# Second layer norm and expert gate: gate logits taken from raw rows with centred gate weights, normed rows moved to the scalar engine

A Trainium2 kernel in raw Bass, reviewed for correctness before it was run.

## The reference

~~~python
import numpy as np
import jax
import jax.numpy as jnp
def _softmax(x, axis=-1):
    return jax.nn.softmax(x, axis=axis)
def _gelu(x):
    return jax.nn.gelu(x, approximate=True)
def _silu(x):
    return jax.nn.silu(x)
def _sigmoid(x):
    return jax.nn.sigmoid(x)
def _layernorm(x, axis=-1, eps=1e-05):
    m = jnp.mean(x, axis=axis, keepdims=True)
    v = jnp.var(x, axis=axis, keepdims=True)
    return (x - m) / jnp.sqrt(v + eps)
def _scatter_add(tgt, idx, src, axis=0):
    return tgt.at[idx].add(src)
def _segment_sum(src, seg, n):
    return jax.ops.segment_sum(src, seg, n)
kernel_name = 'mk_gps_d1_gnn_r16_01db31'
def setup_inputs(seed: int=0):
    np.random.seed(seed)
    _w = jnp.asarray
    def _rec_inputs():
        import jax
        import jax.numpy as jnp
        _gk = jax.random.key(seed)
        x = -0.0003713 + 1 * jax.random.normal(jax.random.fold_in(_gk, 1), (3125, 256), jnp.float32)
        _s = jax.random.randint(jax.random.fold_in(_gk, 2), (25000,), 0, 3125, jnp.int32)
        _d = jax.random.randint(jax.random.fold_in(_gk, 3), (25000,), 0, 3125, jnp.int32)
        _loop = jnp.arange(3125, dtype=jnp.int32)
        src = jnp.concatenate([_s, _d, _loop])
        dst = jnp.concatenate([_d, _s, _loop])
        _o = jnp.argsort(dst, stable=True)
        src = src[_o]
        dst = dst[_o]
        edge_weight = jax.random.uniform(jax.random.fold_in(_gk, 12), (53125,), jnp.float32, 0.0, 0.999999)
        return (x, src, dst, edge_weight)
    x, src, dst, edge_weight = _rec_inputs()
    def _L0_gnn_setup():
        import jax, jax.numpy as jnp
        import numpy as np
        N_NODES = 3125
        key = jax.random.key(seed)
        k1, k2, k3, k4, k5 = jax.random.split(key, 5)
        x = jax.random.normal(k1, (N_NODES, 256), dtype=jnp.float32)
        edge_row = jax.random.randint(k2, (50000,), 0, N_NODES, dtype=jnp.int32)
        edge_col = jax.random.randint(k3, (50000,), 0, N_NODES, dtype=jnp.int32)
        edge_val = jax.random.uniform(k4, (50000,), dtype=jnp.float32)
        W = jax.random.normal(k5, (256, 256), dtype=jnp.float32) * 0.0625
        b = jnp.zeros((256,), dtype=jnp.float32)
        return {'x': x, 'edge_row': edge_row, 'edge_col': edge_col, 'edge_val': edge_val, 'W': W, 'b': b}
    _L0_gnn_all = _L0_gnn_setup()
    _L0_gnn_in = {k: v for k, v in _L0_gnn_all.items() if k in ('W', 'b')}
    del _L0_gnn_all
    def _L0_mix_setup():
        import jax, jax.numpy as jnp
        import numpy as np
        NHEAD = 8
        ATT_EPS = 1e-06
        LN_EPS = 1e-05
        def _layernorm(x, g, b):
            mu = jnp.mean(x, axis=-1, keepdims=True)
            var = jnp.mean(jnp.square(x - mu), axis=-1, keepdims=True)
            return (x - mu) * jax.lax.rsqrt(var + LN_EPS) * g + b
        key = jax.random.key(seed)
        ks = jax.random.split(key, 7)
        N, L, C = (4, 1024, 256)
        s = 1.0 / np.sqrt(C)
        return {'x': jax.random.normal(ks[0], (N, L, C), jnp.float32), 'Wq': jax.random.normal(ks[1], (C, C), jnp.float32) * s, 'Wk': jax.random.normal(ks[2], (C, C), jnp.float32) * s, 'Wv': jax.random.normal(ks[3], (C, C), jnp.float32) * s, 'Wm': jax.random.normal(ks[4], (C, C), jnp.float32) * s, 'W1': jax.random.normal(ks[5], (2 * C, 2 * C), jnp.float32) * (1.0 / np.sqrt(2 * C)), 'W2': jax.random.normal(ks[6], (2 * C, C), jnp.float32) * (1.0 / np.sqrt(2 * C)), 'g1': jnp.ones((C,), jnp.float32), 'b1': jnp.zeros((C,), jnp.float32), 'g2': jnp.ones((C,), jnp.float32), 'b2': jnp.zeros((C,), jnp.float32)}
    _L0_mix_all = _L0_mix_setup()
    _L0_mix_in = {k: v for k, v in _L0_mix_all.items() if k in ('Wq', 'Wk', 'Wv', 'Wm', 'W1', 'W2', 'g1', 'b1', 'g2', 'b2')}
    del _L0_mix_all
    def _L0_ffn_setup():
        import jax, jax.numpy as jnp
        import numpy as np
        D_MODEL = 256
        N_EXPERTS = 16
        HIDDEN = 512
        SCALE = 0.02
        key = jax.random.key(seed)
        ks = jax.random.split(key, 5)
        x = jax.random.normal(ks[0], (4, 512, D_MODEL), dtype=jnp.float32)
        gate_w = jax.random.normal(ks[1], (D_MODEL, N_EXPERTS), dtype=jnp.float32) * SCALE
        gate_b = jnp.zeros((N_EXPERTS,), dtype=jnp.float32)
        w1 = jax.random.normal(ks[2], (N_EXPERTS, D_MODEL, HIDDEN), dtype=jnp.float32) * SCALE
        w2 = jax.random.normal(ks[3], (N_EXPERTS, D_MODEL, HIDDEN), dtype=jnp.float32) * SCALE
        w3 = jax.random.normal(ks[4], (N_EXPERTS, HIDDEN, D_MODEL), dtype=jnp.float32) * SCALE
        return {'x': x, 'gate_w': gate_w, 'gate_b': gate_b, 'w1': w1, 'w2': w2, 'w3': w3}
    _L0_ffn_all = _L0_ffn_setup()
    _L0_ffn_in = {k: v for k, v in _L0_ffn_all.items() if k in ('gate_w', 'gate_b', 'w1', 'w2', 'w3')}
    del _L0_ffn_all
    return {'x': x, 'src': src, 'dst': dst, 'edge_weight': edge_weight, 'L0_gnn_W': _L0_gnn_in['W'], 'L0_gnn_b': _L0_gnn_in['b'], 'L0_mix_Wq': _L0_mix_in['Wq'], 'L0_mix_Wk': _L0_mix_in['Wk'], 'L0_mix_Wv': _L0_mix_in['Wv'], 'L0_mix_Wm': _L0_mix_in['Wm'], 'L0_mix_W1': _L0_mix_in['W1'], 'L0_mix_W2': _L0_mix_in['W2'], 'L0_mix_g1': _L0_mix_in['g1'], 'L0_mix_b1': _L0_mix_in['b1'], 'L0_mix_g2': _L0_mix_in['g2'], 'L0_mix_b2': _L0_mix_in['b2'], 'L0_ffn_gate_w': _L0_ffn_in['gate_w'], 'L0_ffn_gate_b': _L0_ffn_in['gate_b'], 'L0_ffn_w1': _L0_ffn_in['w1'], 'L0_ffn_w2': _L0_ffn_in['w2'], 'L0_ffn_w3': _L0_ffn_in['w3']}
def reference(x, src, dst, edge_weight, L0_gnn_W, L0_gnn_b, L0_mix_Wq, L0_mix_Wk, L0_mix_Wv, L0_mix_Wm, L0_mix_W1, L0_mix_W2, L0_mix_g1, L0_mix_b1, L0_mix_g2, L0_mix_b2, L0_ffn_gate_w, L0_ffn_gate_b, L0_ffn_w1, L0_ffn_w2, L0_ffn_w3):
    import jax
    import jax.numpy as jnp
    def _L0_gnn_ref(x, edge_row, edge_col, edge_val, W, b):
        import jax, jax.numpy as jnp
        import numpy as np
        N_NODES = 3125
        msgs = edge_val[:, None] * x[edge_col]
        agg = jax.ops.segment_sum(msgs, edge_row, num_segments=N_NODES)
        return jnp.einsum('nf,of->no', agg, W) + b
    def _L0_mix_ref(x, Wq, Wk, Wv, Wm, W1, W2, g1, b1, g2, b2):
        import jax, jax.numpy as jnp
        import numpy as np
        NHEAD = 8
        ATT_EPS = 1e-06
        LN_EPS = 1e-05
        def _layernorm(x, g, b):
            mu = jnp.mean(x, axis=-1, keepdims=True)
            var = jnp.mean(jnp.square(x - mu), axis=-1, keepdims=True)
            return (x - mu) * jax.lax.rsqrt(var + LN_EPS) * g + b
        N, L, C = x.shape
        H = NHEAD
        D = C // H
        q = (x @ Wq).reshape(N, L, H, D)
        k = (x @ Wk).reshape(N, L, H, D)
        v = (x @ Wv).reshape(N, L, H, D)
        Q = jax.nn.elu(q) + 1.0
        K = jax.nn.elu(k) + 1.0
        v = v / L
        KV = jnp.einsum('nshd,nshv->nhdv', K, v)
        Z = 1.0 / (jnp.einsum('nlhd,nhd->nlh', Q, K.sum(axis=1)) + ATT_EPS)
        msg = jnp.einsum('nlhd,nhdv,nlh->nlhv', Q, KV, Z) * L
        msg = msg.reshape(N, L, C) @ Wm
        msg = _layernorm(msg, g1, b1)
        h = jnp.concatenate([x, msg], axis=-1) @ W1
        h = jax.nn.relu(h) @ W2
        msg = _layernorm(h, g2, b2)
        return x + msg
    def _L0_ffn_ref(x, gate_w, gate_b, w1, w2, w3):
        import jax, jax.numpy as jnp
        import numpy as np
        D_MODEL = 256
        N_EXPERTS = 16
        HIDDEN = 512
        SCALE = 0.02
        n_experts = w1.shape[0]
        logits = jnp.einsum('bsd,de->bse', x, gate_w) + gate_b
        probs = jax.nn.softmax(logits, axis=-1)
        top_probs, top_idx = jax.lax.top_k(probs, 2)
        top_probs = top_probs / jnp.sum(top_probs, axis=-1, keepdims=True)
        dispatch = jnp.sum(jax.nn.one_hot(top_idx, n_experts, dtype=x.dtype) * top_probs[..., None], axis=-2)
        h1 = jnp.einsum('bsd,edh->bseh', x, w1)
        h2 = jnp.einsum('bsd,edh->bseh', x, w2)
        hidden = jax.nn.silu(h1) * h2
        expert_out = jnp.einsum('bseh,eho->bseo', hidden, w3)
        return jnp.einsum('bseo,bse->bso', expert_out, dispatch)
    xn = _layernorm(x, axis=-1)
    x = x + _L0_gnn_ref(xn, src, dst, edge_weight, L0_gnn_W, L0_gnn_b) + _L0_mix_ref(xn[None], L0_mix_Wq, L0_mix_Wk, L0_mix_Wv, L0_mix_Wm, L0_mix_W1, L0_mix_W2, L0_mix_g1, L0_mix_b1, L0_mix_g2, L0_mix_b2)[0]
    x = x + _L0_ffn_ref(_layernorm(x, axis=-1)[None], L0_ffn_gate_w, L0_ffn_gate_b, L0_ffn_w1, L0_ffn_w2, L0_ffn_w3)[0]
    return x
_drawn_inputs = setup_inputs
def setup_inputs(seed=0):
    import zlib
    import numpy as np
    out = dict(_drawn_inputs(seed))
    spreads = {'L0_gnn_b': (0.0, 0.1),
     'L0_mix_g1': (1.0, 0.2),
     'L0_mix_b1': (0.0, 0.382),
     'L0_mix_g2': (1.0, 0.2),
     'L0_mix_b2': (0.0, 0.1),
     'L0_ffn_gate_b': (0.0, 0.8)}
    factors = {'L0_ffn_gate_w': 8.0, 'L0_ffn_w1': 8.0, 'L0_ffn_w2': 8.0, 'L0_ffn_w3': 8.0}
    for name, (base, spread) in spreads.items():
        noise = np.random.default_rng([zlib.crc32(name.encode()), seed]).standard_normal(out[name].shape)
        drawn = base * np.exp(spread * noise) if base else spread * noise
        out[name] = jnp.asarray(drawn.astype(out[name].dtype))
    for name, factor in factors.items():
        out[name] = (out[name] * factor).astype(out[name].dtype)
    return out
~~~

## The kernel before

This version passed the check below.

Parts that the change does not touch are left out, as marked.

~~~python
import math
from contextlib import ExitStack
import concourse.bass as bass
from concourse import mybir
ALU = mybir.AluOpType
ACT = mybir.ActivationFunctionType
F32 = mybir.dt.float32
BF16 = mybir.dt.bfloat16
F16 = mybir.dt.float16
I32 = mybir.dt.int32
U32 = mybir.dt.uint32
AX = mybir.AxisListType.X
DVE = (mybir.EngineType.DVE,)
PE = (mybir.EngineType.PE,)
SP = (mybir.EngineType.SP,)
P = 128
U = 5
LN_EPS = 1e-5
ATT_EPS = 1e-6
HEADS = 8
def gps_layer(nc, x, src, dst, edge_weight, gnn_W, gnn_b, Wq, Wk, Wv, Wm, W1, W2, g1, b1, g2, b2,
              gate_w, gate_b, ew1, ew2, ew3, out):
    N, C = x.shape
    KC = C // P
    NT = -(-N // P)
    LAST = N - (NT - 1) * P
    TURNS = NT // U
    E = src.shape[0]
    NG = 13
    COLS = -(-E // P)
    GE = COLS // NG
    GT = GE
    LAST_ROW = E - (P - 1) * COLS
    BINS = NT
    CROSS = BINS - 1
    STEPS = GT + CROSS
    FIELDS = 5
    MID = 2048
    CH = 8
    CHUNKS = GE // CH
    GC = 4
    EVEN = P - 16
    ROUND = LAST // 16 * 16
    YS = 4
    BATCH = 8
    HOTS = 2 * BATCH
    PAIRS = CROSS // 2
    EVICTS = GT + PAIRS
    RING = 4
    UNITS = GT // 2 + PAIRS
    HID = W1.shape[1]
    HC = HID // P
    NE = gate_w.shape[1]
    EH = ew1.shape[2]
    EHC = EH // P
    ETILES = (2 * N + NE * (P - 1)) // P
    HD = C // HEADS
    HPC = P // HD
    WS = 4
# ... lines 60 to 62 left out
    y_rows = nc.dram_tensor("y_rows", [N, C], F32).ap()
    n3_rows = nc.dram_tensor("n3_rows", [N, C], F32).ap()
    chosen_rows = nc.dram_tensor("chosen_rows", [(2 * NT + ETILES) * P, C], F32).ap()
    with ExitStack() as ctx:
        def sb(name, shape, dt=F32):
            return ctx.enter_context(nc.sbuf_tensor(name, shape, dt))
        def sem(name):
            return ctx.enter_context(nc.semaphore(name))
# ... lines 71 to 95 left out
        XK = sb("XK", [P, KC, C])
        keys_sum = sb("keys_sum", [P, C])
        KV = sb("KV", [P, KC, P + 1])
        KVd = sb("KVd", [P, KC, P + HPC])
        slot_twice = sb("slot_twice", [P, 2, 2, NT, 2], BF16)
        tile_twice = sb("tile_twice", [P, 2, NT, 2], BF16)
        iota_b = sb("iota_b", [P, P], BF16)
        token = sb("token", [P, NT])
        owner = sb("owner", [1, ETILES], I32)
        first_owner = sb("first_owner", [1, WS], I32)
        tiny = sb("tiny", [P, 8, 32])
        epsc = sb("epsc", [P, 1])
        x_stat = sb("x_stat", [P, NT, 8])
        x_root = sb("x_root", [P, 2, NT])
        stat = sb("stat", [P, 2, 2, 11])
        q_neg, q_elu = wky[:, 0, :], wky[:, 1, :]
        tok = wv[:, :, :]
        feat = sb("feat", [P, KC, 2 * P])
        relu_h = sb("relu_h", [P, HC, 2 * P])
        first_use = sb("first_use", [P, CROSS * P])
        assert CROSS == 3 * BATCH and 5 * COLS <= CROSS * P
        edge_i = first_use[:, 0:2 * COLS].bitcast(I32).rearrange("p (a c) -> p a c", a=2)
        edge_part = first_use[:, 2 * COLS:4 * COLS].bitcast(I32).rearrange("p (a c) -> p a c", a=2)
        weight_in = first_use[:, 4 * COLS:5 * COLS]
        cross_hots = first_use[:, :].rearrange("p (b c) -> p b c", c=P)
        pieces = sb("pieces", [P, COLS // 2, FIELDS, 2], F16)
        piece = [pieces[:, :, f, :] for f in range(FIELDS)]
# ... lines 123 to 161 left out
        at = [0]
        def ring(width, slots_=U, start=None):
            if start is not None:
                at[0] = start
            a = arena[:, at[0]:at[0] + slots_ * width].rearrange("p (s c) -> p s c", c=width)
            at[0] += slots_ * width
            return a
        y_ring = w1[:, :, :].rearrange("p k n -> p (k n)").rearrange("p (s c) -> p s c", c=C)
        keys_of, k_neg = w2[:, :, :], wm[:, :, :]
        assert at[0] <= 2 * GT * C
        n3 = ring(C, NT, NT * C)
        n3T = ring(C, 8)
        logitsT = [first_use[0:NE, h * 4 * P:(h + 1) * 4 * P] for h in range(2)]
        assert at[0] <= 2 * GT * C
        e_xT = ring(C, 2, 0)
        e_act = ring(EH, 2)
        e_hid = ring(EH, 2)
        e_y = ring(C, WS)
        e_space = xnT[:, :, :].rearrange("p k n -> p (k n)")
        slot_size = 2 * KC * EH + EHC * C
        e_slots = [arena[:, at[0] + s * slot_size:at[0] + (s + 1) * slot_size] for s in range(WS - 1)] + [e_space[:, 0:slot_size]]
        e_w1, e_w2, e_w3 = ([a[:, b:b + n] for a in e_slots]
                            for b, n in ((0, KC * EH), (KC * EH, KC * EH), (2 * KC * EH, EHC * C)))
        e_end = at[0] + (WS - 1) * slot_size
        e_x = e_space[:, slot_size:slot_size + WS * C].rearrange("p (s c) -> p s c", c=C)
# ... lines 187 to 206 left out
        psum = ctx.enter_context(nc.psum_tensor("psum", [P, 8 * 512], F32))
# ... lines 208 to 222 left out
        hot_ready, act_hot_ready, met, evicted = sem("hot_ready"), sem("act_hot_ready"), sem("met"), sem("evicted")
        scaled = sem("scaled")
        cross_hot_ready, d_root = sem("cross_hot_ready"), sem("d_root")
        list_kept, list_turned, listT_kept, list_picked, picks_kept = (
            sem("list_kept"), sem("list_turned"), sem("listT_kept"), sem("list_picked"), sem("picks_kept"))
        gathered = [[sem(f"gathered{h}_{q}") for q in range(GT // GC)] for h in range(2)]
        slot_hot_ready = sem("slot_hot_ready")
        d_q, d_exp, d_elu, d_att, d_msg = sem("d_q"), sem("d_exp"), sem("d_elu"), sem("d_att"), sem("d_msg")
        d_msgT, d_msgT_kept, d_merged, d_n1 = sem("d_msgT"), sem("d_msgT_kept"), sem("d_merged"), sem("d_n1")
        d_n1T, d_n1T_kept, d_hidden, d_relu, d_down, d_down_read = (
            sem("d_n1T"), sem("d_n1T_kept"), sem("d_hidden"), sem("d_relu"), sem("d_down"), sem("d_down_read"))
        d_var, d_std = [sem(f"d_var{n}") for n in range(2)], [sem(f"d_std{n}") for n in range(2)]
        n3_ready, n3_stored, n3_turned, n3T_kept, gated, gate_made, gate_kept = sem("n3_ready"), sem("n3_stored"), sem("n3_turned"), sem("n3T_kept"), sem("gated"), sem("gate_made"), sem("gate_kept")
        logits_read, gap_ready, exp_ready, choice_counts, choice_prefix, slots_ready = sem("logits_read"), sem("gap_ready"), sem("exp_ready"), sem("choice_counts"), sem("choice_prefix"), sem("slots_ready")
        etiles_made, row_numbers, tile_numbers = sem("etiles_made"), sem("row_numbers"), sem("tile_numbers")
        places_made, tokens_summed, tokens_ready = sem("places_made"), sem("tokens_summed"), sem("tokens_ready")
        e_weights = [sem(f"e_weights{s}") for s in range(WS)]
        e_rows = [sem(f"e_rows{s}") for s in range(WS)]
        e_turned, e_feat, e_h1, e_h2, e_silu, e_hidden, e_out, e_out_sb = (
            sem("e_turned"), sem("e_feat"), sem("e_h1"), sem("e_h2"), sem("e_silu"), sem("e_hidden"), sem("e_out"), sem("e_out_sb"))
        e_saved = [sem(f"e_saved{s}") for s in range(WS)]
        chosen_back, out_ready, out_written = [sem(f"chosen_back{i}") for i in range(TURNS)], sem("out_ready"), sem("out_written")
        def pair_of(i):
            return list(range(2 * i, min(2 * i + 2, NT)))
        def edges_of(a, g, k=None):
            first = g * GE + (0 if k is None else k * CH)
# ... lines 249 to 260 left out
        def _(sp):
            def load_x(i):
                if i < TURNS - 1:
                    sp.dma_start(agg[:, i * U:(i + 1) * U, :], x_tiles[:, i * U:(i + 1) * U, :]).then_inc(x_loaded[i], 16)
                else:
                    sp.dma_start(agg[:, NT - U:NT - 1, :], x_tiles[:, NT - U:NT - 1, :]).then_inc(x_loaded[i], 16)
                    sp.wait_ge(zero_pad, 1)
                    sp.dma_start(agg[0:LAST, NT - 1, :], x[(NT - 1) * P:N, :]).then_inc(x_loaded[i], 16)
            chunks = "(k p) n -> p k n"
            load_x(0)
# ... lines 271 to 274 left out
            for a, b in ((edge_i[:, 0, :], src), (edge_i[:, 1, :], dst), (weight_in[:, :], edge_weight)):
                for first, end in ((0, EVEN), (EVEN, P - 1)):
                    sp.dma_start(a[first:end, :], b[first * COLS:end * COLS].rearrange("(p c) -> p c", c=COLS)).then_inc(edges_loaded, 16)
                sp.dma_start(a[P - 1:P, 0:LAST_ROW], b[(P - 1) * COLS:E].rearrange("(p c) -> p c", p=1)).then_inc(edges_loaded, 16)
            for a, b in ((bias_row[:, 0, :], b2), (bias_row[:, 1, :], gnn_b)):
                sp.dma_start(a, b.rearrange("(a c) -> a c", a=1).to_broadcast([P, C])).then_inc(biases_loaded, 16)
            for a, b in ((wky[:, :, 0:C], Wk), (wv[:, :, :], Wv)):
                sp.dma_start(a, b.rearrange(chunks, p=P)).then_inc(first_weights, 16)
# ... lines 283 to 299 left out
            for i in range(TURNS):
                sp.wait_ge(n3_ready, (i + 1) * U)
                if i < TURNS - 1:
                    sp.dma_start(n3_tiles[:, i * U:(i + 1) * U, :], n3[:, i * U:(i + 1) * U, :]).then_inc(n3_stored, 16)
                else:
                    sp.dma_start(n3_tiles[:, i * U:NT - 1, :], n3[:, i * U:NT - 1, :]).then_inc(n3_stored, 16)
                    for first, end in ((0, ROUND), (ROUND, LAST)):
                        sp.dma_start(n3_rows[(NT - 1) * P + first:(NT - 1) * P + end, :], n3[first:end, NT - 1, :]).then_inc(n3_stored, 16)
            def e_owner(its):
                return nc.values_load(its, engines=SP, min_val=0, max_val=NE - 1,
# ... lines 310 to 316 left out
            sp.wait_ge(slots_ready, 1)
            sp.wait_ge(n3_stored, 16 * TURNS + 32)
            for s in range(WS):
                if s == WS - 1:
# ... lines 321 to 336 left out
            for i in range(TURNS):
                both = backs[i]
                whole = U if i < TURNS - 1 else U - 1
                sp.dma_start(both[:, :, 0:whole, :], chosen[:, :, i * U:i * U + whole, :]).then_inc(chosen_back[i], 16)
                if whole < U:
                    for first, end in ((0, ROUND), (ROUND, LAST)):
                        sp.dma_start(both[first:end, :, whole, :], chosen[first:end, :, NT - 1, :]).then_inc(chosen_back[i], 16)
            out_tiles = out[0:(NT - 1) * P, :].rearrange("(t p) c -> p t c", p=P)
            for i in range(TURNS):
                sp.wait_ge(out_ready, i + 1)
                if i < TURNS - 1:
                    sp.dma_start(out_tiles[:, i * U:(i + 1) * U, :], agg[:, i * U:(i + 1) * U, :]).then_inc(out_written, 16)
                else:
                    sp.dma_start(out_tiles[:, i * U:NT - 1, :], agg[:, i * U:NT - 1, :]).then_inc(out_written, 16)
                    for first, end in ((0, ROUND), (ROUND, LAST)):
                        sp.dma_start(out[(NT - 1) * P + first:(NT - 1) * P + end, :], agg[first:end, NT - 1, :]).then_inc(out_written, 16)
            sp.wait_ge(out_written, 16 * (TURNS + 2))
        @block.scalar
        def _(act):
            act.sem_inc(e_silu, 2)
            act.wait_ge(consts_ready, 1)
            def x_roots(i):
                own = slice(i % TURNS * U, (i % TURNS + 1) * U)
                act.wait_ge(var_ready, i + 1)
                act.activation(x_root[:, 0, own], x_stat[:, own, 7], ACT.Sqrt, bias=epsc[:, 0:1]).then_inc(std_ready, 1)
            def cross_hot(g, b):
                act.wait_ge(picks_kept, g + 1)
# ... lines 364 to 368 left out
                act.drain()
                act.activation(cross_hots[:, its, :], cross_hots[:, its, :], ACT.Relu, scale=-1.0, bias=1.0).then_inc(cross_hot_ready, 1)
            def own_hot(g, t):
                first = (g * GT + t) % HOTS
# ... lines 373 to 385 left out
            def keep_list(g):
                act.wait_ge(list_turned, g + 1)
                act.activation(listT[:, :], turned_list, ACT.Copy).then_inc(listT_kept, 1)
            def keep_turned(t):
                act.wait_ge(xn_turned, t + 1)
                act.activation(xnT[:, :, t * P:(t + 1) * P], bank[t % 3][:, 0:C].rearrange("p (k c) -> p k c", k=KC), ACT.Copy)\
                    .then_inc(xnT_kept, 1)
            def keep_y(t):
                act.wait_ge(y_made, t + 1)
                if t >= 2 * YS and t % YS == 0:
                    act.wait_ge(y_stored[(t // YS) % 2], 16 * (t // (2 * YS)))
                act.activation(y_ring[:, t % (2 * YS), :], bank[3 + t % 2][:, 0:C], ACT.Copy).then_inc(y_kept, 1)
            y_tiles = y_rows[0:(NT - 1) * P, :].rearrange("(t p) c -> p t c", p=P)
            def store_y(i):
# ... lines 400 to 406 left out
            def exp_keys(t):
# ... lines 408 to 411 left out
                act.drain()
                act.activation(k_neg[:, t % KC, :], k_neg[:, t % KC, :], ACT.Exp, scale=-1.0).then_inc(k_exp, 1)
            x_roots(0)
            x_roots(1)
            act.wait_ge(gnn_turned, 1)
            act.activation(wky[:, :, C:2 * C], bank[6][:, :].rearrange("p (k n) -> p k n", k=KC), ACT.Copy).then_inc(gnnT_ready, 1)
            for t in range(NT + 2):
                if t < NT:
# ... lines 420 to 431 left out
            def query_exp(i):
# ... lines 433 to 435 left out
                act.drain()
                act.activation(q_neg[:, 0:w], q_neg[:, 0:w], ACT.Exp, scale=-1.0).then_inc(d_exp, 1)
            def message_turned(i):
                act.wait_ge(d_msgT, i + 1)
                w = len(pair_of(i)) * P
                act.activation(feat[:, :, 0:w], bank[4][:, 0:KC * w].rearrange("p (k c) -> p k c", k=KC), ACT.Copy).then_inc(d_msgT_kept, 1)
            def std(n, i):
                act.wait_ge(d_var[n], i + 1)
                w = len(pair_of(i))
                act.activation(stat[:, n, 0:w, 8], stat[:, n, 0:w, 7], ACT.Sqrt, bias=epsc[:, 0:1]).then_inc(d_std[n], 1)
            def n1_turned(i):
                act.wait_ge(d_n1T, i + 1)
# ... lines 448 to 464 left out
            act.wait_ge(xk_added, NT)
            act.activation(XK[:, :, :], bank[5][:, :].rearrange("p (k c) -> p k c", k=KC), ACT.Copy).then_inc(xk_ready, 1)
            scale_rows(0, 1)
            query_exp(0)
# ... lines 469 to 518 left out
                    if more:
                        scale_rows(g + 1, 2)
                        own_hot(g + 1, 8)
                        scale_rows(g + 1, 3)
                        scale_rows(g + 1, 4)
                        scale_rows(g + 1, 5)
                        scale_rows(g + 1, 6)
                if g == 0:
                    own_hot(1, BATCH)
                    for q in (3, 4, 5, 6):
                        scale_rows(1, q)
            def turned(t):
                act.wait_ge(n3_turned, t + 1)
                if t >= 8 and t % 4 == 0:
                    act.wait_ge(gate_made, t // 4 - 1)
                act.activation(n3T[:, t % 8, :], bank[t % 4][:, 0:C], ACT.Copy).then_inc(n3T_kept, 1)
            def logits_kept(q):
                w = (min(4 * q + 4, NT) - 4 * q) * P
                act.wait_ge(gate_made, q + 1)
                if q >= 2:
                    act.wait_ge(gated, 4 * q - 4)
                act.activation(logitsT[q % 2][:, 0:w], bank[4 + q % 2][0:NE, 0:w], ACT.Copy).then_inc(gate_kept, 1)
            x_roots(TURNS)
            x_roots(TURNS + 1)
            for i in range(TURNS):
                if 1 <= i < TURNS - 1:
                    x_roots(TURNS + i + 1)
                for t in range(i * U, (i + 1) * U):
                    turned(t)
                    if t % 4 == 2 and t >= 6:
                        logits_kept(t // 4 - 1)
            for q in range((NT - 3) // 4, -(-NT // 4)):
                logits_kept(q)
            act.preload_act_table(ACT.Exp)
            act.wait_ge(gap_ready, 1)
            act.activation(gates[:, 1, :], gates[:, 0, :], ACT.Exp).then_inc(exp_ready, 1)
            for c in range(2):
                act.wait_ge(etiles_made, c + 1)
                act.activation(numbered[:, c, :, 0, :], in_etile[:, c, :, :], ACT.Copy, scale=token[:, 0:1]).then_inc(row_numbers, 1)
            act.preload_act_table(ACT.Silu)
            with act.Fori(0, ETILES // 2) as i:
                for h in range(2):
                    n = 2 * i + h
                    act.wait_ge(e_h1, n + 3)
                    act.wait_ge(e_hidden, n + 1)
# ... lines 564 to 566 left out
        def _(pool):
# ... lines 568 to 613 left out
            def gather(g):
# ... lines 615 to 618 left out
                for t in range(GT):
                    if g == 0:
                        pool.wait_ge(xk_added, min(9 + t // 2, NT))
                    if g >= 1 and (g - 1) * STEPS + STEPS * t // GT > 0:
                        pool.wait_ge(met, (g - 1) * STEPS + STEPS * t // GT)
# ... lines 624 to 636 left out
            pool.wait_ge(tokens_ready, 1)
            pool.wait_ge(n3_stored, 16 * TURNS + 32)
            for n in range(WS):
                e_gather(n)
# ... lines 641 to 646 left out
        def _(pe):
# ... lines 648 to 650 left out
            def prefix(g):
# ... lines 652 to 658 left out
                pe.matmul(ends_row, ones[:, 0:GT], count_end, start=True, stop=True)
                pe.matmul(ends_col, count_end, ones[:, 0:1], start=True, stop=True).then_inc(prefix_ready, 1)
            def reorder(g, k):
                pe.wait_ge(record_ready, g * CHUNKS + k + 1)
# ... lines 663 to 669 left out
            def turn_list(g):
                pe.wait_ge(list_kept, g + 1)
                if 2 <= g < NG - 1:
                    pe.wait_ge(prefix_kept, g + 2)
                pe.transpose(turned_list, node[g % 2], ident[:, :]).then_inc(list_turned, 1)
            def pick_list(g):
                pe.wait_ge(listT_kept, g + 1)
# ... lines 677 to 905 left out
                    if b % BATCH == 0:
                        pe.wait_ge(cross_hot_ready, (g * CROSS + b) // BATCH + 1)
                    if b % 2 == 0:
                        pe.wait_ge(evicted, evictions_before(g, unit))
                    pe.matmul(bank_of(g, unit)[:, (b % 2) * C:(b % 2 + 1) * C], cross_hots[:, b, :],
                              rows[h][:, bass.ds(row_of[b], 1), :].rearrange("p t c -> p (t c)"),
                              start=True, stop=True).then_inc(met, 1)
                    if g == 0:
                        beside_first(GT + b)
                    else:
                        beside(g, GT + b)
            pe.wait_ge(weights_loaded, 16 * 8)
            query(0)
            for g in range(NG):
                add_up(g)
            def turn_n3(t):
                pe.wait_ge(n3_ready, t + 1)
                if t >= 4:
                    pe.wait_ge(n3T_kept, t - 3)
                for k in range(KC):
                    last = pe.transpose(bank[t % 4][:, k * P:(k + 1) * P], n3[:, t, k * P:(k + 1) * P], ident[:, :])
                last.then_inc(n3_turned, 1)
            BATCHES = -(-NT // 4)
            def batch_of(q):
                return list(range(4 * q, min(4 * q + 4, NT)))
            def gate(q):
                n = len(batch_of(q))
                pe.wait_ge(n3T_kept, 4 * q + n)
                if q >= 2:
                    pe.wait_ge(gate_kept, q - 1)
                first = 4 * (q % 2)
                for k in range(KC):
                    last = pe.matmul(bank[4 + q % 2][0:NE, 0:n * P], gw[:, k, :], n3T[:, first:first + n, k * P:(k + 1) * P],
                                     start=(k == 0), stop=(k == KC - 1))
                last.then_inc(gate_made, 1)
            def turn_logits(q):
                pe.wait_ge(gate_kept, q + 1)
                if q >= 2:
                    pe.wait_ge(logits_read, q - 1)
                for t in batch_of(q):
                    pe.transpose(bank[6 + q % 2][:, t * NE:(t + 1) * NE], logitsT[q % 2][:, t % 4 * P:(t % 4 + 1) * P], ident[0:NE, 0:NE])\
                        .then_inc(gated, 1)
            for t in range(NT):
                turn_n3(t)
                if t % 4 == 1 and t >= 5:
                    gate(t // 4 - 1)
                if t % 4 == 2 and t >= 10:
                    turn_logits(t // 4 - 2)
            for q in range((NT - 2) // 4, BATCHES):
                gate(q)
                turn_logits(q - 1)
            turn_logits(BATCHES - 1)
            pe.wait_ge(choice_counts, 1)
            pe.matmul(bank[7][:, 0:NE], before[:, :], tiny[:, 0, 0:NE], start=True, stop=True)
            pe.matmul(bank[7][:, 32:32 + NE], ones[:, :], tiny[:, 0, 0:NE], start=True, stop=True).then_inc(choice_prefix, 1)
            for c in range(2):
                for s in (places_made, row_numbers, tile_numbers):
                    pe.wait_ge(s, c + 1)
                for t in range(NT):
                    tokens = P if t < NT - 1 else LAST
                    last = pe.matmul(bank[6][:, 0:2 * ETILES], in_place[0:tokens, c, t, :],
                                     numbered[0:tokens, c, t, :, :].rearrange("p b n -> p (b n)"),
                                     start=(c == 0 and t == 0), stop=(c == 1 and t == NT - 1))
            last.then_inc(tokens_summed, 1)
            def e_turn(n, q, s):
# ... lines 971 to 1014 left out
        def _(dve):
            for s in (e_feat, e_hidden):
                dve.sem_inc(s, 2)
            dve.sem_inc(e_out_sb, WS)
            def x_stats(i):
                if i < TURNS:
                    dve.wait_ge(x_loaded[i], 16 if i < TURNS - 1 else 32)
# ... lines 1022 to 1027 left out
                last.then_inc(var_ready, 1)
            def x_root_of(i):
                dve.wait_ge(std_ready, i + 1)
                own = slice(i % TURNS * U, (i % TURNS + 1) * U)
# ... lines 1032 to 1082 left out
            def make_record(g, k):
# ... lines 1084 to 1088 left out
                dve.tensor_tensor(record[k % 2][:, :, :, :, :].rearrange("p a f t b -> p a f (t b)"),
                                  tiles.unsqueeze(2).to_broadcast([P, CH // 2, FIELDS, 2 * GT]),
                                  own.unsqueeze(2).to_broadcast([P, CH // 2 * FIELDS, GT, 2]), ALU.mult).then_inc(record_ready, 1)
            def mark_slots(g, k):
                if g * CHUNKS + k >= 2:
# ... lines 1094 to 1150 left out
            def keep_picked(g):
                dve.wait_ge(list_picked, g + 1)
                dve.tensor_tensor(picked[g % 2][:, :], bin_base[:, :], picked_list, ALU.subtract).then_inc(picks_kept, 1)
            def sum_keys(t):
                dve.drain()
# ... lines 1156 to 1158 left out
                return dve.tensor_tensor(keys_sum[0:n, :], keys_sum[0:n, :], keys_of[0:n, t % 4, :], ALU.add)
            def keys(first, end):
                for t in range(first, end):
                    dve.wait_ge(k_exp, t + 1)
# ... lines 1163 to 1220 left out
            def hot_batch(g, t):
                first = (g * GT + t) % HOTS
                dve.tensor_tensor(hot[:, first:first + BATCH, :], iota[:, :].unsqueeze(1).to_broadcast([P, BATCH, P]),
                                  node_in_bin[g % 2][:, t:t + BATCH].unsqueeze(2).to_broadcast([P, BATCH, P]), ALU.is_equal).then_inc(hot_ready, 1)
            def evict_row(g, t, its_bin):
                own = agg[:, bass.ds(its_bin, 1), :].rearrange("p t c -> p (t c)")
                dve.wait_ge(met, g * STEPS + (t | 1) + 1)
                dve.wait_ge(evicted, g * EVICTS + t)
                dve.tensor_tensor(own, bank_of(g, t // 2)[:, (t % 2) * C:(t % 2 + 1) * C], own, ALU.add).then_inc(evicted, 1)
            def evict_pair(g, a):
                own = agg[:, 2 * a + 1:2 * a + 3, :].rearrange("p t c -> p (t c)")
                dve.wait_ge(met, g * STEPS + GT + 2 * a + 2)
                dve.wait_ge(evicted, g * EVICTS + GT + a)
                dve.tensor_tensor(own, bank_of(g, GT // 2 + a), own, ALU.add).then_inc(evicted, 1)
            def keys_and_values():
                dve.wait_ge(kv_made, 1)
                for m in range(KC):
                    dve.tensor_scalar(KV[:, m, 0:P], bank[6][:, (m + 1) * P:(m + 2) * P], 1.0 / N, None, ALU.mult)
                    dve.tensor_copy(KV[:, m, P:P + 1], bank[6][:, m:m + 1])
                dve.drain()
                for a in range(HPC):
                    own = slice(a * HD, (a + 1) * HD)
                    dve.tensor_copy(KVd[own, :, a * HD:(a + 1) * HD], KV[own, :, a * HD:(a + 1) * HD])
                    dve.tensor_copy(KVd[own, :, P + a:P + a + 1], KV[own, :, P:P + 1])
                dve.drain().then_inc(kvd_ready, 1)
            def query_elu(i):
                w = KC * len(pair_of(i)) * P
                dve.wait_ge(d_exp, i + 1)
                dve.scalar_tensor_tensor(q_elu[:, 0:w], bank[5][:, 0:w], 0.0, q_neg[:, 0:w], ALU.max, ALU.add).then_inc(d_elu, 1)
            def message_sums(i):
                n = len(pair_of(i))
                dve.wait_ge(d_att, i + 1)
                for j in range(n):
                    both = bank[5 + j][:, 0:KC * (P + HPC)].rearrange("p (m c) -> p m c", m=KC)
                    dve.tensor_scalar(tiny[:, j, 0:KC * HPC].rearrange("p (m a) -> p m a", m=KC), both[:, :, P:P + HPC], ATT_EPS, None, ALU.add)
            def message_shares(i):
                n = len(pair_of(i))
                dve.reciprocal(tiny[:, 2:2 + n, 0:KC * HPC], tiny[:, 0:n, 0:KC * HPC])
# ... lines 1259 to 1281 left out
            def first_root(i):
                pair_root(0, i)
                dve.drain()
                w = len(pair_of(i))
                dve.scalar_tensor_tensor(stat[:, 0, 0:w, 10], stat[:, 0, 0:w, 6], -1.0, stat[:, 0, 0:w, 9], ALU.mult, ALU.mult).then_inc(d_root, 1)
            def centre(i, j):
                if j < len(pair_of(i)):
                    dve.scalar_tensor_tensor(tok[:, j, :], bank[4][:, j * C:(j + 1) * C], stat[:, 1, j, 6:7], g2r[:, :],
                                             ALU.subtract, ALU.mult).then_inc(d_down_read, 1)
            def add_dense(i, j, step):
                if j < len(pair_of(i)):
                    t = 2 * i + j
                    meets_pair = step > GT and t in range(step - GT, step - GT + 4)
                    if meets_pair:
                        dve.drain()
                    dve.scalar_tensor_tensor(agg[:, t, :], tok[:, j, :], stat[:, 1, j, 9:10], agg[:, t, :], ALU.mult, ALU.add)
                    if meets_pair:
                        dve.drain()
            def beside_first(step):
                if step == 1:
                    keys_and_values()
                    query_elu(0)
                if step == 4:
                    message_sums(0)
                    dve.drain()
                    message_shares(0)
                    dve.drain()
                if step in (5, 6):
                    message(0, step - 5)
                if step == 11:
                    mark_bins(2)
                    keep_picked(1)
                if step == 13:
                    dve.drain()
                    count_marks(2)
# ... lines 1317 to 1494 left out
            def add_up(g, its_bin):
                if g == 0:
                    hot_batch(0, 0)
                for step in range(STEPS):
# ... lines 1499 to 1503 left out
                        evict_pair(g, (step - GT) // 2)
                    if g == 0:
                        beside_first(step)
                    else:
                        beside(g, step)
                    if g + 1 < NG and step == (GT + 1 if g == 0 else 31):
                        its_bin = bins_named(g + 1)
                return its_bin
            dve.wait_ge(base_ready, 1)
            its_bin = first_bins
            for g in range(NG):
                its_bin = add_up(g, its_bin)
            dve.drain()
            for i in range(TURNS + 1):
                if i < TURNS:
                    x_stats(TURNS + i)
                if i >= 1:
                    x_root_of(TURNS + i - 1)
                    for t in range((i - 1) * U, i * U):
                        dve.tensor_scalar(n3[:, t, :], agg[:, t, :], x_stat[:, t, 6:7], x_root[:, 1, t:t + 1],
                                          ALU.subtract, ALU.mult).then_inc(n3_ready, 1)
            best, best_at = routing(NT, 8), routing(NT, 8, dt=U32)
            for q in range(-(-NT // 4)):
                own = slice(4 * q, min(4 * q + 4, NT))
                dve.wait_ge(gated, own.stop)
                dve.tensor_tensor(logits[:, own, :], bank[6 + q % 2][:, own.start * NE:own.stop * NE].rearrange("p (t e) -> p t e", e=NE),
                                  gate_row[:, :].unsqueeze(1).to_broadcast([P, own.stop - own.start, NE]), ALU.add).then_inc(logits_read, 1)
                dve.drain()
                for t in range(own.start, own.stop):
                    dve.max(best[:, t, :], logits[:, t, :])
                dve.drain()
                for t in range(own.start, own.stop):
                    dve.max_index(best_at[:, t, :], best[:, t, :], logits[:, t, :])
            dve.drain()
            hot1, hot2 = routing(NE, NT), routing(NE, NT)
            iota_e = iota[:, 0:NE].unsqueeze(2).to_broadcast([P, NE, NT])
            for c, chosen in ((0, hot1), (1, hot2)):
                dve.tensor_tensor(chosen, best_at[:, :, c].unsqueeze(1).to_broadcast([P, NE, NT]), iota_e, ALU.is_equal)
            dve.tensor_tensor(gates[:, 0, :], best[:, :, 1], best[:, :, 0], ALU.subtract).then_inc(gap_ready, 1)
            taken = routing(NE, NT)
            run = routing(1 + NE * NT)
            dve.memset(run[:, 0:1], 0.0)
            dve.drain()
            dve.tensor_tensor(taken, hot1, hot2, ALU.add)
            dve.drain()
            dve.tensor_scalar(taken[:, :, NT - 1], taken[:, :, NT - 1], valid[:, NT - 1:NT], None, ALU.mult)
# ... lines 1550 to 1554 left out
            end = run[:, 1:1 + NE * NT].rearrange("p (e t) -> p e t", t=NT)[:, :, NT - 1]
            dve.tensor_tensor(tiny[:, 0, 0:NE], end, begin, ALU.subtract).then_inc(choice_counts, 1)
            dve.wait_ge(choice_prefix, 1)
            tiles_i = routing(NE, dt=I32)
# ... lines 1559 to 1566 left out
            over, last_of = routing(ETILES, NE), routing(ETILES)
            def owners_of(first, end, to):
                whole = [1, end - first, NE]
                dve.tensor_tensor(over[0:1, first:end], tiny[0:1, 2, 0:NE].unsqueeze(1).to_broadcast(whole),
# ... lines 1571 to 1573 left out
                dve.drain()
                dve.tensor_scalar(to[0:1, :], last_of[0:1, first:end], float(NE - 1), None, ALU.min).then_inc(slots_ready, 1)
            dve.tensor_tensor(tiny[:, 3, 0:NE], tiny[:, 2, 0:NE], tiny[:, 1, 0:NE], ALU.subtract)
            owners_of(0, WS, first_owner)
# ... lines 1578 to 1604 left out
            def number_tiles(c):
                to, whole = by_twos(numbered[:, c, :, 1, :], ETILES)
                dve.tensor_tensor(to, by_twos(in_etile[:, c, :, :], ETILES)[0], tile_twice[:, c, :, :].unsqueeze(2).to_broadcast(whole),
                                  ALU.mult).then_inc(tile_numbers, 1)
            for c in range(2):
                mark_choice(in_etile, 1, c, ETILES, etiles_made)
# ... lines 1611 to 1640 left out
            def e_gated(n, h):
# ... lines 1642 to 1644 left out
                dve.nop(nofuse=True)
                dve.tensor_tensor(e_hid[:, h, :], bank[2 + h][:, :], e_act[:, h, :], ALU.mult).then_inc(e_hidden, 1)
            def e_result(n, q, s):
                dve.wait_ge(e_out, n + 3)
# ... lines 1649 to 1681 left out
_INS = ['x', 'src', 'dst', 'edge_weight', 'L0_gnn_W', 'L0_gnn_b', 'L0_mix_Wq', 'L0_mix_Wk', 'L0_mix_Wv', 'L0_mix_Wm',
        'L0_mix_W1', 'L0_mix_W2', 'L0_mix_g1', 'L0_mix_b1', 'L0_mix_g2', 'L0_mix_b2', 'L0_ffn_gate_w', 'L0_ffn_gate_b',
        'L0_ffn_w1', 'L0_ffn_w2', 'L0_ffn_w3']
_OUTS = [((3125, 256), 'float32')]
def kernel(**inputs):
# ... lines 1687 to 1692 left out
    for name in _INS:
        a = _np.ascontiguousarray(inputs[name])
        arrays[f"in_{name}_dram"] = a
        args.append(nc.dram_tensor(f"in_{name}_dram", a.shape, _mybir.dt.from_np(a.dtype), kind="ExternalInput").ap())
    for i, (shape, dtype) in enumerate(_OUTS):
        dt = _mybir.dt.from_np(_np.dtype(dtype))
        args.append(nc.dram_tensor(f"out_{i}_dram", shape, dt, kind="ExternalOutput").ap())
# ... lines 1700 to 1703 left out
~~~

## The change

The change takes the second layer norm off the path to the gate. The gate weights are centred once by subtracting each column's mean. The PE can then transpose the raw rows in `agg` as soon as aggregation ends, and the logits are scaled by the reciprocal root and given their bias afterwards. Tokens now come out on the partitions directly, so the logits need no second transpose. The normed rows for the experts are written by the scalar engine as `scale*x + bias`, beside the vector engine's routing work.

~~~diff
--- before.py
+++ after.py
@@ -105,9 +105,9 @@
         first_owner = sb("first_owner", [1, WS], I32)
         tiny = sb("tiny", [P, 8, 32])
         epsc = sb("epsc", [P, 1])
         x_stat = sb("x_stat", [P, NT, 8])
-        x_root = sb("x_root", [P, 2, NT])
+        x_root = sb("x_root", [P, 3, NT])
         stat = sb("stat", [P, 2, 2, 11])
         q_neg, q_elu = wky[:, 0, :], wky[:, 1, :]
         tok = wv[:, :, :]
         feat = sb("feat", [P, KC, 2 * P])
@@ -170,9 +170,8 @@
         keys_of, k_neg = w2[:, :, :], wm[:, :, :]
         assert at[0] <= 2 * GT * C
         n3 = ring(C, NT, NT * C)
         n3T = ring(C, 8)
-        logitsT = [first_use[0:NE, h * 4 * P:(h + 1) * 4 * P] for h in range(2)]
         assert at[0] <= 2 * GT * C
         e_xT = ring(C, 2, 0)
         e_act = ring(EH, 2)
         e_hid = ring(EH, 2)
@@ -231,9 +230,10 @@
         d_msgT, d_msgT_kept, d_merged, d_n1 = sem("d_msgT"), sem("d_msgT_kept"), sem("d_merged"), sem("d_n1")
         d_n1T, d_n1T_kept, d_hidden, d_relu, d_down, d_down_read = (
             sem("d_n1T"), sem("d_n1T_kept"), sem("d_hidden"), sem("d_relu"), sem("d_down"), sem("d_down_read"))
         d_var, d_std = [sem(f"d_var{n}") for n in range(2)], [sem(f"d_std{n}") for n in range(2)]
-        n3_ready, n3_stored, n3_turned, n3T_kept, gated, gate_made, gate_kept = sem("n3_ready"), sem("n3_stored"), sem("n3_turned"), sem("n3T_kept"), sem("gated"), sem("gate_made"), sem("gate_kept")
+        n3_ready, n3_stored, row_turned, rowT_kept, gated = sem("n3_ready"), sem("n3_stored"), sem("row_turned"), sem("rowT_kept"), sem("gated")
+        gate_summed, gate_centred, rows_done, roots_ready = sem("gate_summed"), sem("gate_centred"), sem("rows_done"), sem("roots_ready")
         logits_read, gap_ready, exp_ready, choice_counts, choice_prefix, slots_ready = sem("logits_read"), sem("gap_ready"), sem("exp_ready"), sem("choice_counts"), sem("choice_prefix"), sem("slots_ready")
         etiles_made, row_numbers, tile_numbers = sem("etiles_made"), sem("row_numbers"), sem("tile_numbers")
         places_made, tokens_summed, tokens_ready = sem("places_made"), sem("tokens_summed"), sem("tokens_ready")
         e_weights = [sem(f"e_weights{s}") for s in range(WS)]
@@ -527,29 +527,25 @@
                     own_hot(1, BATCH)
                     for q in (3, 4, 5, 6):
                         scale_rows(1, q)
             def turned(t):
-                act.wait_ge(n3_turned, t + 1)
-                if t >= 8 and t % 4 == 0:
-                    act.wait_ge(gate_made, t // 4 - 1)
-                act.activation(n3T[:, t % 8, :], bank[t % 4][:, 0:C], ACT.Copy).then_inc(n3T_kept, 1)
-            def logits_kept(q):
-                w = (min(4 * q + 4, NT) - 4 * q) * P
-                act.wait_ge(gate_made, q + 1)
-                if q >= 2:
-                    act.wait_ge(gated, 4 * q - 4)
-                act.activation(logitsT[q % 2][:, 0:w], bank[4 + q % 2][0:NE, 0:w], ACT.Copy).then_inc(gate_kept, 1)
-            x_roots(TURNS)
-            x_roots(TURNS + 1)
+                act.wait_ge(row_turned, t + 1)
+                if t >= 8:
+                    act.wait_ge(gated, t - 7)
+                act.activation(n3T[:, t % 8, :], bank[t % 4][:, 0:C], ACT.Copy).then_inc(rowT_kept, 1)
+            def normed(i):
+                act.wait_ge(roots_ready, i + 1)
+                for t in range(i * U, (i + 1) * U):
+                    act.activation(n3[:, t, :], agg[:, t, :], ACT.Identity, scale=x_root[:, 1, t:t + 1], bias=x_root[:, 2, t:t + 1])\
+                        .then_inc(n3_ready, 1)
             for i in range(TURNS):
-                if 1 <= i < TURNS - 1:
-                    x_roots(TURNS + i + 1)
                 for t in range(i * U, (i + 1) * U):
                     turned(t)
-                    if t % 4 == 2 and t >= 6:
-                        logits_kept(t // 4 - 1)
-            for q in range((NT - 3) // 4, -(-NT // 4)):
-                logits_kept(q)
+                    if t % U == 1:
+                        x_roots(TURNS + i)
+                if i >= 1:
+                    normed(i - 1)
+            normed(TURNS - 1)
             act.preload_act_table(ACT.Exp)
             act.wait_ge(gap_ready, 1)
             act.activation(gates[:, 1, :], gates[:, 0, :], ACT.Exp).then_inc(exp_ready, 1)
             for c in range(2):
@@ -914,48 +910,35 @@
                         beside_first(GT + b)
                     else:
                         beside(g, GT + b)
             pe.wait_ge(weights_loaded, 16 * 8)
+            for k in range(KC):
+                last = pe.matmul(bank[4][:, 0:NE], ones[:, :], gw[:, k, :], start=(k == 0), stop=(k == KC - 1))
+            last.then_inc(gate_summed, 1)
             query(0)
             for g in range(NG):
                 add_up(g)
-            def turn_n3(t):
-                pe.wait_ge(n3_ready, t + 1)
+            def turn_row(t):
                 if t >= 4:
-                    pe.wait_ge(n3T_kept, t - 3)
+                    pe.wait_ge(rowT_kept, t - 3)
                 for k in range(KC):
-                    last = pe.transpose(bank[t % 4][:, k * P:(k + 1) * P], n3[:, t, k * P:(k + 1) * P], ident[:, :])
-                last.then_inc(n3_turned, 1)
-            BATCHES = -(-NT // 4)
-            def batch_of(q):
-                return list(range(4 * q, min(4 * q + 4, NT)))
-            def gate(q):
-                n = len(batch_of(q))
-                pe.wait_ge(n3T_kept, 4 * q + n)
-                if q >= 2:
-                    pe.wait_ge(gate_kept, q - 1)
-                first = 4 * (q % 2)
+                    last = pe.transpose(bank[t % 4][:, k * P:(k + 1) * P], agg[:, t, k * P:(k + 1) * P], ident[:, :])
+                last.then_inc(row_turned, 1)
+            def gate(t):
+                pe.wait_ge(rowT_kept, t + 1)
+                if t % 4 == 0 and t >= 8:
+                    pe.wait_ge(logits_read, t // 4 - 1)
                 for k in range(KC):
-                    last = pe.matmul(bank[4 + q % 2][0:NE, 0:n * P], gw[:, k, :], n3T[:, first:first + n, k * P:(k + 1) * P],
+                    last = pe.matmul(bank[6 + t // 4 % 2][:, t * NE:(t + 1) * NE], n3T[:, t % 8, k * P:(k + 1) * P], gw[:, k, :],
                                      start=(k == 0), stop=(k == KC - 1))
-                last.then_inc(gate_made, 1)
-            def turn_logits(q):
-                pe.wait_ge(gate_kept, q + 1)
-                if q >= 2:
-                    pe.wait_ge(logits_read, q - 1)
-                for t in batch_of(q):
-                    pe.transpose(bank[6 + q % 2][:, t * NE:(t + 1) * NE], logitsT[q % 2][:, t % 4 * P:(t % 4 + 1) * P], ident[0:NE, 0:NE])\
-                        .then_inc(gated, 1)
-            for t in range(NT):
-                turn_n3(t)
-                if t % 4 == 1 and t >= 5:
-                    gate(t // 4 - 1)
-                if t % 4 == 2 and t >= 10:
-                    turn_logits(t // 4 - 2)
-            for q in range((NT - 2) // 4, BATCHES):
-                gate(q)
-                turn_logits(q - 1)
-            turn_logits(BATCHES - 1)
+                last.then_inc(gated, 1)
+            pe.wait_ge(gate_centred, 1)
+            pe.wait_ge(rows_done, 1)
+            for t in range(NT + 2):
+                if t < NT:
+                    turn_row(t)
+                if t >= 2:
+                    gate(t - 2)
             pe.wait_ge(choice_counts, 1)
             pe.matmul(bank[7][:, 0:NE], before[:, :], tiny[:, 0, 0:NE], start=True, stop=True)
             pe.matmul(bank[7][:, 32:32 + NE], ones[:, :], tiny[:, 0, 0:NE], start=True, stop=True).then_inc(choice_prefix, 1)
             for c in range(2):
@@ -1242,8 +1225,13 @@
                     own = slice(a * HD, (a + 1) * HD)
                     dve.tensor_copy(KVd[own, :, a * HD:(a + 1) * HD], KV[own, :, a * HD:(a + 1) * HD])
                     dve.tensor_copy(KVd[own, :, P + a:P + a + 1], KV[own, :, P:P + 1])
                 dve.drain().then_inc(kvd_ready, 1)
+            def centre_gate():
+                dve.wait_ge(gate_summed, 1)
+                for k in range(KC):
+                    last = dve.scalar_tensor_tensor(gw[:, k, :], bank[4][:, 0:NE], -1.0 / C, gw[:, k, :], ALU.mult, ALU.add)
+                last.then_inc(gate_centred, 1)
             def query_elu(i):
                 w = KC * len(pair_of(i)) * P
                 dve.wait_ge(d_exp, i + 1)
                 dve.scalar_tensor_tensor(q_elu[:, 0:w], bank[5][:, 0:w], 0.0, q_neg[:, 0:w], ALU.max, ALU.add).then_inc(d_elu, 1)
@@ -1300,8 +1288,9 @@
             def beside_first(step):
                 if step == 1:
                     keys_and_values()
                     query_elu(0)
+                    centre_gate()
                 if step == 4:
                     message_sums(0)
                     dve.drain()
                     message_shares(0)
@@ -1512,29 +1501,37 @@
             dve.wait_ge(base_ready, 1)
             its_bin = first_bins
             for g in range(NG):
                 its_bin = add_up(g, its_bin)
-            dve.drain()
-            for i in range(TURNS + 1):
-                if i < TURNS:
-                    x_stats(TURNS + i)
-                if i >= 1:
-                    x_root_of(TURNS + i - 1)
-                    for t in range((i - 1) * U, i * U):
-                        dve.tensor_scalar(n3[:, t, :], agg[:, t, :], x_stat[:, t, 6:7], x_root[:, 1, t:t + 1],
-                                          ALU.subtract, ALU.mult).then_inc(n3_ready, 1)
+            dve.drain().then_inc(rows_done, 1)
+            def roots(i):
+                own = slice(i * U, (i + 1) * U)
+                x_root_of(TURNS + i)
+                dve.scalar_tensor_tensor(x_root[:, 2, own], x_stat[:, own, 6], -1.0, x_root[:, 1, own], ALU.mult, ALU.mult).then_inc(roots_ready, 1)
             best, best_at = routing(NT, 8), routing(NT, 8, dt=U32)
-            for q in range(-(-NT // 4)):
+            def choose(q):
                 own = slice(4 * q, min(4 * q + 4, NT))
+                whole = [P, own.stop - own.start, NE]
                 dve.wait_ge(gated, own.stop)
                 dve.tensor_tensor(logits[:, own, :], bank[6 + q % 2][:, own.start * NE:own.stop * NE].rearrange("p (t e) -> p t e", e=NE),
-                                  gate_row[:, :].unsqueeze(1).to_broadcast([P, own.stop - own.start, NE]), ALU.add).then_inc(logits_read, 1)
+                                  x_root[:, 1, own].unsqueeze(2).to_broadcast(whole), ALU.mult).then_inc(logits_read, 1)
+                dve.drain()
+                dve.tensor_tensor(logits[:, own, :], logits[:, own, :], gate_row[:, :].unsqueeze(1).to_broadcast(whole), ALU.add)
                 dve.drain()
                 for t in range(own.start, own.stop):
                     dve.max(best[:, t, :], logits[:, t, :])
                 dve.drain()
                 for t in range(own.start, own.stop):
                     dve.max_index(best_at[:, t, :], best[:, t, :], logits[:, t, :])
+            x_stats(TURNS)
+            for i in range(TURNS):
+                if i + 1 < TURNS:
+                    x_stats(TURNS + i + 1)
+                roots(i)
+                if i >= 1:
+                    choose(i - 1)
+            for q in range(TURNS - 1, -(-NT // 4)):
+                choose(q)
             dve.drain()
             hot1, hot2 = routing(NE, NT), routing(NE, NT)
             iota_e = iota[:, 0:NE].unsqueeze(2).to_broadcast([P, NE, NT])
             for c, chosen in ((0, hot1), (1, hot2)):
~~~

## The check

The check is the build for the chip, then a run in the instruction-level simulator with its race detector on. The run must end, and the outputs must be finite and agree with the reference within bounds. The ways it can end:

A. it passes
B. a data race: two accesses to the same memory (SBUF, PSUM or DRAM) that nothing orders, a PSUM bank conflict among them
C. a semaphore race: a wait that different increments can meet, or an increment or clear that is not ordered with a wait and can change what the wait sees
D. deadlock or hang: instructions wait on each other for ever, whether the build finds the cycle, the simulator stops, or the run times out
E. NaN or inf turns up in an output or on the way
F. wrong values: finite, but they differ from the reference by more than the check allows
G. a read of memory that was never written or still holds another tile's data, or an access out of bounds
H. the build refuses the kernel: no space, an operand or instruction that the hardware rules do not allow, or a check of the builder such as low-precision accumulation
I. the chip stops the program with an error

## The review, before the run

**Algebra.** (x − m)·r·G equals r·(x·(G − colmean G)). `ones` against `gw`, summed over both chunks, puts the column sum on every partition. `centre_gate` then forms `bank[4]*(-1/C) + gw`. `choose` multiplies by `x_root[:, 1]` and adds `gate_row`. `roots` gives −mean·r, so `normed` yields (x − mean)·r. All of it is fp32, and row means are small beside the spread, so cancellation is mild. A flipped top-2 choice needs a near tie.

**`bank[4]` for the column sums.** Its earlier user is `keep_y`, last at t = 23. The sum follows `pe.wait_ge(weights_loaded, 16 * 8)`. That PE has by then waited for the `y_kept` of ACT's last copy is likely, but that wait lies in omitted lines. The next writer is the message transpose, which needs DVE's `message(0, …)` at steps 5 and 6, after `centre_gate` at step 1.

**`gw`.** PE reads it, `gate_summed` orders DVE's in-place update, and `gate_centred` orders the later gates. Whether `weights_loaded` covers the `gw` load lies in omitted lines. The old gate had no other wait of its own for it, so this is likely. This is the place that deserves the least trust.

**`agg`.** `dve.drain().then_inc(rows_done, 1)` follows every eviction and dense add, and PE waits on it. ACT reads `agg` after `roots_ready`. DVE next writes `agg` after `chosen_back`, which sits downstream of `n3_stored` and therefore of ACT.

**Banks 0–3.** `turn_row(t)` waits for `rowT_kept >= t-3`, so the copy of t−4 is done. The first four follow `rows_done`.

**Banks 6 and 7.** `gate(8)`, 12, 16, 20 and 24 wait for `logits_read` 1 to 5, which is exactly the `choose` that read the same bank. `choose(q)` waits until all of its tiles are gated. The highest column is 25·16 = 400, inside a bank. Each start/stop pair closes before the next start. As the Trainium skill's PSUM page says, a start clears bits and not data, so finished neighbours survive. Bank 6's earlier ACT readers precede `rowT_kept` 1.

**`n3T`.** Slot t%8 is rewritten after `gated >= t-7`, so `gate(t-8)` is done. The aliased gather rows were read by earlier PE matmuls, which complete before `row_turned`.

**Deadlock.** `x_roots(5+i)` follows `turned(5i+1)`.
- `roots(1)` needs `turned(6)`, which needs no gate that waits for a `choose`.
- `roots(2)` needs `turned(11)`. PE reaches row 11 after `gate(8)`, which needs `choose(0)`, issued after `roots(1)`.
- `roots(3)` needs `turned(16)`. PE passes `gate(12)`, which needs `choose(1)`, issued after `roots(2)`.
- `roots(4)` needs `turned(21)`. PE passes `gate(16)`, which needs `choose(2)`, issued after `roots(3)`.
- `gate(20)` needs `choose(3)`, but it comes after `turn_row(22)`, so `roots(4)` is not held by it.
- `choose(4)` to `choose(6)` need gates 20, 24 and 25, and `gate(24)` needs only `choose(4)`.

`normed(i-1)` needs `roots_ready` = i from `roots(i-1)`, which needs `x_roots(TURNS + i - 1)`, and that stands one trip earlier on ACT. No cycle remains.

**Counts.** `n3_ready` rises 5 per `normed`, matching SP's `(i + 1) * U`. The seven stores give 112 = 16·5 + 32. `var_ready` and `std_ready` keep their totals. Each semaphore has one incrementing engine.

**`x_root`.** Slot 1 is read straight after `x_root_of`, as the old code did, so its drain is already relied on. `choose(i-1)` reads rows up to 4i−1, and `roots(0..i)` cover up to 5i+4. The new slot 2 is written before `roots_ready`. It costs 100 bytes per partition.

**Operands.** The new DVE forms take one PSUM input, and the broadcast shapes match. ACT already takes a pointer scale elsewhere, and its affine stage accepts a pointer bias. The Trainium skill's ScalarE page lists identity among the filler functions in every table set.

**Padding and leftovers.** Pad rows of the last tile were already normed and transposed, so they are finite. The net gain is two semaphores. `logitsT` and the removed semaphores have no remaining visible user.

Chances: A 86%, B 5%, C 1%, D 2%, E 1%, F 2%, G 1%, H 2%, I 0%.

Forecast: A

## The result

The version passed the check. It also gave the right result on a Trainium2 chip.

## Why

The version passed the simulator with its race detector on, and it gave the right result on a Trainium2 chip. No run with a part left out is shown, so each slip below is "not run".

**Three engines in a ring.** The riskiest place is the loop among PE, ACT and DVE, with N = 3125, NT = 25, TURNS = 5. On ACT, `if t % U == 1: x_roots(TURNS + i)` places `x_roots(8)` after `turned(16)` and `x_roots(9)` after `turned(21)`. On DVE, `roots(i)` stands before `choose(i - 1)`. On PE, the trip for row t runs `turn_row(t)` and then `gate(t - 2)`.

The tightest case is `roots(4)`. It needs `x_roots(9)`, which needs row 21. PE turns row 21 after `gate(18)`, and the last bank wait before that is in `gate(16)`, for `logits_read` 3. That is `choose(2)`, which stands after `roots(3)` and before `roots(4)`. `gate(20)` waits for `choose(3)`, which stands after `roots(4)`, but PE reaches it only after turning rows 21 and 22.

The margin is one row. With `t % U == 3`, `x_roots(9)` would follow `turned(23)`. Row 23 comes after `gate(20)` in PE's order, `gate(20)` waits for `choose(3)`, and `choose(3)` comes after `roots(4)` in DVE's order. That closes a cycle (not run).

**Banks 6 and 7.** `gate(t)` writes `bank[6 + t // 4 % 2]`, and at t = 8, 12, 16, 20 and 24 it waits for `logits_read` 1, 2, 3, 4 and 5. Those are `choose(0)` to `choose(4)`, each of which read that same bank. `choose(q)` waits `gated` up to `own.stop`, so while DVE reads one of the two, PE's gates can write only the other. Waiting for one count fewer would let PE write a bank under DVE's read (not run).

Each tile's two matmuls run back to back, with start on the first. As the review noted, such a start clears status bits and not data, so finished neighbouring columns stay.

**Rows and ring slots.** `agg` holds the finished sums when `dve.drain().then_inc(rows_done, 1)` fires, and PE waits on it before the first `turn_row`. After that, PE, DVE and ACT only read `agg` in this stretch. `turned(t)` waits `gated` t − 7, so `gate(t - 8)` has read slot `t % 8`. `turn_row(t)` waits `rowT_kept` t − 3, so ACT has copied row t − 4 out of the same bank.

**Centring.** PE signals `gate_summed` after reading `gw`. `centre_gate` waits for it, rewrites `gw` in place and signals `gate_centred`, for which PE waits before any gate. Both chunks are summed, and −1/C uses the full width of 256. Had the centring been left out, each expert's logit would carry r·m·ΣG, which differs between experts and could change the choice (not run).

**Scale and bias.** `choose(i - 1)` reads reciprocal roots of tiles up to 4i − 1, while `roots(0)` to `roots(i)` have made them up to 5i + 4. ACT's `normed(i)` waits `roots_ready` i + 1, and that increment sits on the instruction that writes slot 2. In `choose`, `dve.drain()` stands between the multiply and the add on `logits`.

**What is not settled.** The `gw` load and the rest of `x_root_of` after its wait and its slice are among the lines left out. The clean run shows that the load is ordered before its first read, but not by which line. How near any routing choice came to a tie is not shown either.

## On a chip

Nothing shown says whether the race detector reports a back-to-back read after write on one engine, such as `roots` reading slot 1 just after `x_root_of`. The Trainium skill's VectorE page reports stale reads on trn2 between consecutive instructions with no semaphore. Here the reported chip result was right, though whether a drain stands inside `x_root_of` is not visible.

## The review in hindsight

The forecast was right. The deciding step was the walk through the ring of waits, above all "`gate(20)` needs `choose(3)`, but it comes after `turn_row(22)`, so `roots(4)` is not held by it." It put each waiter and holder in code order and closed the likeliest hang. The count of `logits_read` 1 to 5 against gates 8, 12, 16, 20 and 24 closed the bank reuse.

Two points are loose. "`choose(4)` to `choose(6)` need gates 20, 24 and 25" gives values of `gated`, not calls: the last call is `gate(24)`. And the deadlock part did not say that the position of `x_roots` has only one row to spare. For `gw` the review said openly that the ordering lies in omitted lines; the clean run supports its guess.

## What to carry to other kernels

When a change lets one engine run ahead and feeds results back through another, list the waits in each engine's program order and find the trip where the feedback is tightest. Here the final statistics turn had a margin of one row. For banks that alternate, match each reuse wait to the very read of that same bank. When a normalisation is moved past a matmul, check that the weights are corrected before that matmul first reads them and that every factor is ready before it is applied.
